# A change to a kernel

A Trainium2 kernel in Tile for eight cores. Each change is traced through the code before it is run; then its result is given, and at the end why.

## The inputs

From the reference program:

~~~python
kernel_name = 'mk_prb_d1_jaxref_r4_e89807'
_drawn_inputs = setup_float32
def setup_float32(seed: int=0):
    np.random.seed(seed)
    _w = jnp.asarray
    def _L0_attn_setup():
        import jax, jax.numpy as jnp
        import numpy as np
        B, T, D, H, R = (1, 1024, 256, 16, 64)
        HD = D // H
        STD = 0.02
        def _low_rank_proj(x, a, b):
            mid = jnp.einsum('btd,hdr->bhtr', x, a)
            return jnp.einsum('bhtr,hrd->bhtd', mid, b)
        key = jax.random.key(0)
        ks = jax.random.split(key, 8)
        return {'hidden_states': jax.random.normal(ks[0], (B, T, D), jnp.float32), 'q_a': STD * jax.random.normal(ks[1], (H, D, R), jnp.float32), 'q_b': STD * jax.random.normal(ks[2], (H, R, HD), jnp.float32), 'k_a': STD * jax.random.normal(ks[3], (H, D, R), jnp.float32), 'k_b': STD * jax.random.normal(ks[4], (H, R, HD), jnp.float32), 'v_w': STD * jax.random.normal(ks[5], (D, D), jnp.float32), 'v_b': jnp.zeros((D,), jnp.float32), 'o_w': STD * jax.random.normal(ks[6], (D, D), jnp.float32), 'o_b': jnp.zeros((D,), jnp.float32)}
    _L0_attn_in = _L0_attn_setup()
    def _L0_ffn_setup():
        import jax, jax.numpy as jnp
        import numpy as np
        N_EXPERT_CAPACITY = 2
        key = jax.random.key(0)
        k1, k2, k3, k4 = jax.random.split(key, 4)
        B, S, D, E, F = (8, 256, 256, 8, 512)
        x = jax.random.normal(k1, (B, S, D), dtype=jnp.float32)
        choice_w = jax.random.uniform(k2, (E, D), dtype=jnp.float32, minval=-1.0, maxval=1.0) * (1.0 / np.sqrt(D))
        w1 = jax.random.uniform(k3, (E, D, F), dtype=jnp.float32, minval=-1.0, maxval=1.0) * (1.0 / np.sqrt(D))
        w2 = jax.random.uniform(k4, (E, F, D), dtype=jnp.float32, minval=-1.0, maxval=1.0) * (1.0 / np.sqrt(F))
        return {'x': x, 'choice_w': choice_w, 'w1': w1, 'w2': w2}
    _L0_ffn_in = _L0_ffn_setup()
    _d = {'L0_attn_hidden_states': _L0_attn_in['hidden_states'], 'L0_attn_q_a': _L0_attn_in['q_a'], 'L0_attn_q_b': _L0_attn_in['q_b'], 'L0_attn_k_a': _L0_attn_in['k_a'], 'L0_attn_k_b': _L0_attn_in['k_b'], 'L0_attn_v_w': _L0_attn_in['v_w'], 'L0_attn_v_b': _L0_attn_in['v_b'], 'L0_attn_o_w': _L0_attn_in['o_w'], 'L0_attn_o_b': _L0_attn_in['o_b'], 'L0_ffn_choice_w': _L0_ffn_in['choice_w'], 'L0_ffn_w1': _L0_ffn_in['w1'], 'L0_ffn_w2': _L0_ffn_in['w2']}
    _x0 = _d['L0_attn_hidden_states']
    _d['L0_attn_hidden_states'] = jax.random.normal(jax.random.fold_in(jax.random.key(0), 1), (16, 512, 256), dtype=_x0.dtype)
    del _x0
    return _d
def setup_float32(seed=0):
    import zlib
    import numpy as np
    out = dict(_drawn_inputs(seed))
    spreads = {'L0_attn_v_b': (0.0, 0.292), 'L0_attn_o_b': (0.0, 0.1)}
    factors = {'L0_attn_q_a': 8.0,
     'L0_attn_q_b': 8.0,
     'L0_attn_k_a': 8.0,
     'L0_attn_k_b': 8.0,
     'L0_attn_v_w': 4.8}
    for name, (base, spread) in spreads.items():
        noise = np.random.default_rng([zlib.crc32(name.encode()), seed]).standard_normal(out[name].shape)
        drawn = base * np.exp(spread * noise) if base else spread * noise
        out[name] = jnp.asarray(drawn.astype(out[name].dtype))
    for name, factor in factors.items():
        out[name] = (out[name] * factor).astype(out[name].dtype)
    return out
def setup_inputs():
    return {k: jnp.asarray(v).astype(jnp.bfloat16) for k, v in setup_float32(0).items()}
~~~

## The kernel

This version passes the check below.

~~~python
from concourse.libnrt import PhysicalAddress
from concourse.replica_groups import get_dma_mask_from_physical, logical_to_physical_core_id
from itertools import chain
import concourse.bass as bass
import concourse.tile as tile
from concourse import mybir
from concourse.masks import make_identity
F32 = mybir.dt.float32
BF = mybir.dt.bfloat16
I32 = mybir.dt.int32
U16 = mybir.dt.uint16
ACT = mybir.ActivationFunctionType
ALU = mybir.AluOpType
AX = mybir.AxisListType
CORES = ("core_a", "core_b", "hbm")
SHIFT = 26.0
def input_shard_spec():
    return {"L0_attn_hidden_states": (CORES, None, None)}
def kernel(tc, ins, outs):
    nc = tc.nc
    V, A, G, PE, SY = nc.vector, nc.scalar, nc.gpsimd, nc.tensor, nc.sync
    x = ins["L0_attn_hidden_states"]
    out = outs[0]
    NB = 2
    with (
        tc.sbuf_pool(name="cst", bufs=1) as cst,
        tc.sbuf_pool(name="wrk", bufs=2) as wrk,
        tc.sbuf_pool(name="ptp", bufs=12) as ptp,
        tc.psum_pool(name="psc", bufs=2) as psc,
        tc.psum_pool(name="psm", bufs=2) as psm,
        tc.psum_pool(name="psy", bufs=1) as psy,
        tc.tile_pool(name="drm", bufs=1, space=bass.MemoryType.DRAM) as drm,
    ):
        def sb(shape, dt, name):
            return cst.tile(shape, dt, name=name)
        early_cm = tc.sbuf_pool(name="early", bufs=1)
        early = early_cm.__enter__()
        def eb(shape, dt, name):
            return early.tile(shape, dt, name=name)
        def mps(shape, dt, name="mps"):
            return psm.tile(shape, dt, name=name, tag="mps")
        epst = sb([128, 1], F32, "epst")
        V.memset(epst[:], 1e-5)
        warm = sb([128, 1], F32, "warm")
        A.activation(warm[:], epst[:], ACT.Sqrt)
        x_sb = sb([128, 8, 256], BF, "x_sb")
        aT = {(nm, g): eb([128, 1, 1024], BF, f"aT{nm}{g}") for nm in "kq" for g in range(2)}
        def load_aT(nm, g):
            src = ins[f"L0_attn_{nm}_a"][:, :, :].flatten().rearrange("(m c) -> m c", c=128)
            SY.dma_start_transpose(out=aT[nm, g][:], in_=src[1024 * g : 1024 * g + 1024, :])
        qb = eb([128, 16, 2, 16], BF, "qb")
        kb = eb([128, 16, 2, 16], BF, "kb")
        G.memset(kb[:], 0.0)
        G.memset(qb[:], 0.0)
        vw = eb([128, 2, 256], BF, "vw")
        owT = sb([128, 2, 256], BF, "owT")
        cw = eb([8, 256], BF, "cw")
        vb = sb([128, 2], BF, "vb")
        ob = sb([128, 256], BF, "ob")
        w1 = sb([128, 8, 2, 512], BF, "w1")
        w2 = sb([128, 8, 4, 256], BF, "w2")
        xv = x[:, :, :].rearrange("b (t p) d -> p (b t) d", p=128)
        SY.dma_start(out=x_sb[:, 0:4], in_=xv[:, 0:4])
        for nm, t_ in (("k", kb), ("q", qb)):
            src = ins[f"L0_attn_{nm}_b"][:, :, :].rearrange("h r e -> r h e")
            for hh in range(2):
                A.dma_start(out=t_[64 * hh : 64 * hh + 64, :, hh], in_=src)
            load_aT(nm, 0)
        SY.dma_start(out=x_sb[:, 4:8], in_=xv[:, 4:8])
        A.dma_start(out=cw[:], in_=ins["L0_ffn_choice_w"][:, :])
        SY.dma_start(out=vw[:], in_=ins["L0_attn_v_w"][:, :].rearrange("(a p) i -> p a i", p=128))
        xT = eb([128, 2, 1024], BF, "xT")
        for b in range(NB):
            SY.dma_start_transpose(out=xT[:, :, 512 * b : 512 * b + 512], in_=x[b])
        load_aT("k", 1)
        load_aT("q", 1)
        SY.dma_start_transpose(out=owT[:], in_=ins["L0_attn_o_w"][:, :])
        with nc.allow_non_contiguous_dma(reason="512-byte bias vector"):
            A.dma_start(out=vb[:], in_=ins["L0_attn_v_b"][:].rearrange("(a p) -> p a", p=128))
        SY.dma_start(out=ob[:], in_=ins["L0_attn_o_b"][:].partition_broadcast(128))
        for e in range(8):
            SY.dma_start(out=w1[:, e], in_=ins["L0_ffn_w1"][e].rearrange("(p h) f -> p h f", h=2))
        SY.dma_start(out=w2[:, 0:4], in_=ins["L0_ffn_w2"][0:4].rearrange("e (a p) d -> p e a d", p=128))
        SY.dma_start(out=w2[:, 4:8], in_=ins["L0_ffn_w2"][4:8].rearrange("e (a p) d -> p e a d", p=128))
        ip_i = sb([128, 1], I32, "ip_i")
        G.iota(ip_i[:], pattern=[[0, 1]], base=0, channel_multiplier=1)
        f_i = eb([128, 32], I32, "f_i")
        G.iota(f_i[:], pattern=[[1, 32]], base=0, channel_multiplier=0)
        wz = eb([128, 512], BF, "wz")
        V.memset(wz[:], 0.0)
        ident = sb([128, 128], BF, "ident")
        make_identity(nc, ident[:])
        tmp_i = sb([128, 1], I32, "tmp_i")
        maskO = sb([128, 1], F32, "maskO")
        maskE = sb([128, 1], F32, "maskE")
        tmp_i3 = sb([128, 1], I32, "tmp_i3")
        head4 = sb([128, 1], F32, "head4")
        mask4 = sb([128, 4], F32, "mask4")
        shb = sb([128, 1], F32, "shb")
        G.memset(shb[:], -SHIFT)
        vpad = sb([128, NB * 4, 16, 32], BF, "vpad")
        identf = sb([128, 128], F32, "identf")
        make_identity(nc, identf[:])
        ones = sb([128, 128], BF, "ones")
        G.memset(ones[:], 1.0)
        se_i = eb([128, 8], I32, "se_i")
        G.iota(se_i[:], pattern=[[-16, 8]], base=0, channel_multiplier=1)
        sel = sb([128, 2, 8], BF, "sel")
        G.memset(sel[:], 0.0)
        iota_p = sb([128, 1], F32, "iota_p")
        tmp_i2 = sb([128, 1], I32, "tmp_i2")
        c1 = sb([128, 1], F32, "c1")
        same8 = eb([128, 32], F32, "same8")
        bd_i = eb([128, 128], I32, "bd_i")
        G.iota(bd_i[:], pattern=[[1, 128]], base=128, channel_multiplier=-1)
        rep16 = sb([128, 128], BF, "rep16")
        cc_i = eb([128, 8], I32, "cc_i")
        G.iota(cc_i[:], pattern=[[1, 8]], base=0, channel_multiplier=0)
        s4 = eb([128, 2], I32, "s4")
        s4f = eb([128, 2], F32, "s4f")
        maskc = sb([128, 8], F32, "maskc")
        gt = sb([128, 8, 8, 2], BF, "gt")
        tk_i = eb([128, 4], I32, "tk_i")
        G.iota(tk_i[:], pattern=[[128, 4]], base=-256, channel_multiplier=1)
        q8 = eb([128, 1], I32, "q8")
        q8f = eb([128, 1], F32, "q8f")
        st = sb([128, 8, 6], F32, "st")
        mv = sb([128, 8, 2], F32, "mv")
        rstd = sb([128, 8], F32, "rstd")
        xn = sb([128, 8, 256], BF, "xn")
        va = sb([128, 8], F32, "va")
        si = sb([128, 8], I32, "si")
        sq = sb([128, 8], F32, "sq")
        def stats(i):
            V.bn_stats(st[:, i], x_sb[:, i])
            V.bn_aggr(mv[:, i], st[:, i])
        def newton(b):
            bs = slice(4 * b, 4 * b + 4)
            V.tensor_scalar(va[:, bs], mv[:, bs, 1], 1e-5, None, ALU.add)
            yield
            V.tensor_scalar(si[:, bs], va[:, bs].bitcast(I32), 1, None, ALU.logical_shift_right)
            yield
            V.tensor_scalar(rstd[:, bs].bitcast(I32), si[:, bs], -1.0, float(0x5F3759DF), ALU.mult, ALU.add)
            yield
            for _ in range(3):
                V.tensor_tensor(sq[:, bs], rstd[:, bs], rstd[:, bs], ALU.mult)
                yield
                V.scalar_tensor_tensor(sq[:, bs], sq[:, bs], -0.5, va[:, bs], ALU.mult, ALU.mult)
                yield
                V.scalar_tensor_tensor(rstd[:, bs], sq[:, bs], 1.5, rstd[:, bs], ALU.add, ALU.mult)
                yield
        def dsl(ap2, H):
            return ap2.rearrange("p (m h) -> p h m", h=2)[:, H]
        xnT = sb([128, 2, 1024], BF, "xnT")
        def xpose(src, dst, b, e0, e1):
            tp = mps([128, 2, 512], BF)
            for i in range(4):
                for H in range(2):
                    PE.transpose(tp[:, H, 128 * i : 128 * i + 128], dsl(src[:, b * 4 + i], H), ident[:])
            sl = slice(512 * b, 512 * b + 512)
            if e0 is e1 is A:
                A.copy(dst[:, :, sl], tp[:])
            else:
                for H, e in enumerate((e0, e1)):
                    if e is A:
                        A.copy(dst[:, H, sl], tp[:, H])
                    else:
                        V.tensor_copy(dst[:, H, sl], tp[:, H])
        WT = {}
        def w_fold(nm, g, tag, eng):
            b_ = kb if nm == "k" else qb
            wp = psy.tile([128, 8, 2, 16], F32, name="wp", tag=tag) if tag else mps([128, 8, 2, 16], F32)
            for h in range(8):
                PE.matmul(
                    wp[:, h],
                    lhsT=aT[nm, g][:, 0, 128 * h : 128 * h + 128],
                    rhs=b_[:, 8 * g + h],
                    start=True, stop=True,
                )
            w_ = sb([128, 2, 8, 16], BF, f"W{nm}{g}")
            src = wp[:].rearrange("p h a e -> p a h e")
            if eng is A:
                A.copy(w_[:], src)
            else:
                V.tensor_copy(w_[:], src)
            for H in range(2):
                WT[nm, g, H] = w_[:, H].rearrange("p h e -> p (h e)")
        qT = sb([128, 2, 1024], BF, "qT")
        kM = sb([128, 4, 2, 1024], BF, "kM")
        MORD = (0, 2, 1, 3)
        def proj_qk(b, g, qeng=None):
            for nm in ("k", "q"):
                pp = mps([128, 512], F32)
                for H in range(2):
                    PE.matmul(pp[:], lhsT=WT[nm, g, H], rhs=xnT[:, H, 512 * b : 512 * b + 512], start=(H == 0), stop=(H == 1))
                sl = slice(512 * b, 512 * b + 512)
                if nm == "q":
                    if qeng is A:
                        A.copy(qT[:, g, sl], pp[:])
                    else:
                        V.tensor_copy(qT[:, g, sl], pp[:])
                else:
                    kt = wrk.tile([128, 512], BF, name="kt")
                    A.copy(kt[:], pp[:])
                    for m in MORD:
                        V.tensor_scalar(kM[:, m, g, sl], kt[:], mask4[:, m : m + 1], None, ALU.mult)
        vT = sb([128, 2, 256], BF, "vT")
        def lps(shape, dt):
            return psy.tile(shape, dt, name="lps", tag="L")
        cwT = sb([128, 2, 8], BF, "cwT")
        sew = sb([128, 8], F32, "sew")
        order = tc.manual_schedule(
            engines={mybir.EngineType.PE, mybir.EngineType.Activation, mybir.EngineType.DVE, mybir.EngineType.Pool}
        )
        order.__enter__()
        V.tensor_scalar(tmp_i[:], ip_i[:], 16, None, ALU.bitwise_and)
        V.tensor_scalar(tmp_i3[:], ip_i[:], 4, 3, ALU.logical_shift_right, ALU.bitwise_and)
        V.tensor_scalar(tmp_i2[:], ip_i[:], 7, None, ALU.bitwise_and)
        V.tensor_scalar(q8[:], ip_i[:], 31, 3, ALU.bitwise_and, ALU.logical_shift_right)
        V.tensor_scalar(f_i[:], f_i[:], 3, None, ALU.logical_shift_right)
        V.tensor_scalar(maskO[:], tmp_i[:], 16.0, None, ALU.is_equal)
        V.tensor_scalar(maskE[:], tmp_i[:], 0.0, None, ALU.is_equal)
        V.tensor_copy(head4[:], tmp_i3[:])
        V.tensor_scalar(c1[:], tmp_i2[:], 1.0, None, ALU.add)
        V.tensor_copy(q8f[:], q8[:])
        for m in range(4):
            V.tensor_scalar(mask4[:, m : m + 1], head4[:], float(m), None, ALU.is_equal)
        V.tensor_scalar(same8[:], f_i[:], q8f[:], None, ALU.is_equal)
        dm = psc.tile([128, 2, 512], F32, name="dm", tag="sc")
        def warmup(n):
            for i in range(n):
                PE.matmul(dm[:, i % 2], lhsT=wz[:, 0:128], rhs=wz[:], start=True, stop=True, skip_group_check=True)
        warmup(10)
        for i in range(4):
            stats(i)
        A.activation(sq[:, 0:4], mv[:, 0:4, 1], ACT.Sqrt, bias=epst[:])
        V.reciprocal(rstd[:, 0:4], sq[:, 0:4])
        A.activation(warm[:], shb[:], ACT.Exp)
        w_fold("k", 0, "Y", A)
        for i in range(4):
            V.tensor_scalar(xn[:, i], x_sb[:, i], mv[:, i, 0:1], rstd[:, i : i + 1], ALU.subtract, ALU.mult)
        warmup(6)
        w_fold("q", 0, "L", A)
        xpose(xn, xnT, 0, A, V)
        proj_qk(0, 0, A)
        row_i = eb([128, 128, 8], I32, "row_i")
        G.iota(row_i[:], pattern=[[1, 128], [0, 8]], base=1, channel_multiplier=0)
        vp2 = vpad[:].rearrange("p t (h par) w -> p (t h) (par w)", par=2)
        G.memset(vp2[:, :, 16:48], 1.0)
        iotaE = sb([128, 128, 8], BF, "iotaE")
        G.tensor_copy(iotaE[:], row_i[:])
        rl = sb([128, 4, 32], F32, "rl")
        yT = sb([128, 2, NB, 512], BF, "yT")
        pts = {}
        Ls = {}
        us = {}
        late_cm = tc.sbuf_pool(name="late", bufs=1, reuse_waits="tile")
        def lb(shape, dt, name):
            return late.tile(shape, dt, name=name)
        units = [(b, g, qd, kind) for g in range(2) for b in range(NB) for kind in range(5) for qd in range(2)]
        def score(i):
            b, g, qd, kind = units[i]
            u = psc.tile([128, 2, 512], F32, name="u", tag="sc")
            pt = ptp.tile([128, 2, 512], BF, name="pt")
            us[i] = u, pt
            if kind < 2:
                items = [(0, kind, 0)]
            elif kind < 4:
                items = [(0, kind - 2, 1), (384, kind - 2, 3)]
            else:
                items = [(0, 0, 2), (256, 1, 2)]
            for c0, par, j in items:
                n = 512 - 128 * j
                for bank in range(2):
                    r = qd + 2 * bank
                    rows = slice(64 * bank, 64 * bank + 64)
                    PE.matmul(
                        u[:, bank, c0 : c0 + n],
                        lhsT=kM[rows, 2 * qd + par, g, 512 * b + 128 * j : 512 * b + 128 * j + 128],
                        rhs=qT[rows, g, 512 * b + 128 * j : 512 * b + 512],
                        start=True, stop=True, skip_group_check=True,
                    )
                    pts[b, g, r, par, j] = (pt, bank, c0)
        def expo(i):
            u, pt = us.pop(i)
            kind = units[i][3]
            A.activation(pt[:], u[:], ACT.Exp, bias=shb[:], scale=0.25)
            if kind < 2:
                aps = [(pt[:, :, 0:128], [[0, 2], [1, 128]])]
            elif kind < 4:
                aps = [(pt[:, :, 0:128], [[0, 2], [1, 128]]), (pt[:, :, 384:512], [[0, 2], [1, 128]])]
            else:
                blk = pt[:].rearrange("p a (c t) -> p a c t", c=2)[:, :, :, 0:128]
                aps = [(blk, [[0, 2], [0, 2], [1, 128]])]
            for blk, pat in aps:
                G.affine_select(out=blk, in_=blk, pattern=pat, compare_op=ALU.is_ge, fill=0.0, base=0, channel_multiplier=-1)
        def av(b, g):
            Y = {}
            for jps in (((0, 0),), ((0, 1),), ((1, 0), (3, 0)), ((1, 1), (3, 1)), ((2, 0), (2, 1))):
                for j, par in jps:
                    if j == 0:
                        Y[par] = psy.tile([128, 512], F32, name="Y", tag="YL"[par])
                    for r in range(4):
                        pt, bank, c0 = pts[b, g, r, par, j]
                        n = 512 - 128 * j
                        PE.matmul(
                            Y[par][32 * r : 32 * r + 32, 128 * j : 512],
                            lhsT=vpad[:, b * 4 + j, g * 8 + 2 * r + par],
                            rhs=pt[:, bank, c0 : c0 + n],
                            start=(j == 0), stop=(j == 2), skip_group_check=True,
                        )
                yield
            Ya = [wrk.tile([128, 512], BF, name=f"Ya{par}") for par in range(2)]
            A.copy(Ya[0][:], Y[0][:])
            V.tensor_copy(Ya[1][:], Y[1][:])
            yield
            ltp = mps([128, 4, 8], F32)
            for t in range(4):
                for par in range(2):
                    PE.matmul(ltp[:, t], lhsT=Ya[par][:, 128 * t : 128 * t + 128], rhs=sel[:, par], start=(par == 0), stop=(par == 1))
            rr = rl[:, 2 * b + g]
            V.reciprocal(rr, ltp[:].rearrange("p t c -> p (t c)"))
            rlb = wrk.tile([128, 4, 8, 16], BF, name="rlb")
            V.tensor_copy(rlb[:].rearrange("p t c e -> p (t c) e"), rr[:, :, None].to_broadcast([128, 32, 16]))
            yu = wrk.tile([128, 512], BF, name="yu")
            V.tensor_scalar(yu[:], Ya[1][:], maskO[:], None, ALU.mult)
            V.scalar_tensor_tensor(yu[:], Ya[0][:], maskE[:], yu[:], ALU.mult, ALU.add)
            yield
            R = mps([128, 512], F32)
            for t in range(4):
                PE.matmul(R[:, 128 * t : 128 * t + 128], lhsT=rlb[:, t].rearrange("p c e -> p (c e)"), rhs=ident[:], start=True, stop=True)
            V.tensor_tensor(yT[:, g, b], yu[:], R[:], ALU.mult)
            yield
        def g_vT():
            tpv = mps([128, 4, 128], BF)
            for H in range(2):
                for a in range(2):
                    PE.transpose(tpv[:, H * 2 + a], dsl(vw[:, a], H), ident[:])
            yield
            V.tensor_copy(vT[:].rearrange("p h (a o) -> p (h a) o", a=2), tpv[:])
        def g_w(nm):
            w_fold(nm, 1, None, V)
            yield
        def g_proj_v(b):
            for s2 in range(2):
                pp = mps([128, 2, 256], F32)
                for s in range(2):
                    t = b * 4 + s2 * 2 + s
                    for H in range(2):
                        PE.matmul(pp[:, s], lhsT=xnT[:, H, 128 * t : 128 * t + 128], rhs=vT[:, H], start=(H == 0), stop=(H == 1))
                t0 = b * 4 + s2 * 2
                src = pp[:].rearrange("p s (hp par e) -> p (s hp) par e", par=2, e=16)
                dst = vpad[:, t0 : t0 + 2].rearrange("p s (hp par) w -> p (s hp) (par w)", par=2)
                for par in range(2):
                    V.tensor_copy(dst[:, :, par * 48 : par * 48 + 16], src[:, :, par])
                yield
        def g_proj_qk(b, g):
            sl = slice(512 * b, 512 * b + 512)
            for nm in ("k", "q"):
                with tc.high_priority():
                    pp = mps([128, 512], F32)
                    for H in range(2):
                        PE.matmul(pp[:], lhsT=WT[nm, g, H], rhs=xnT[:, H, sl], start=(H == 0), stop=(H == 1))
                yield
                with tc.high_priority():
                    if nm == "q":
                        V.tensor_copy(qT[:, g, sl], pp[:])
                    else:
                        kt = wrk.tile([128, 512], BF, name="kt")
                        A.copy(kt[:], pp[:])
                        for m in MORD:
                            V.tensor_scalar(kM[:, m, g, sl], kt[:], mask4[:, m : m + 1], None, ALU.mult)
        def g_xnT1():
            tp = mps([128, 2, 512], BF)
            for i in range(4):
                for H in range(2):
                    PE.transpose(tp[:, H, 128 * i : 128 * i + 128], dsl(xn[:, 4 + i], H), ident[:])
            yield
            V.tensor_copy(xnT[:, :, 512:1024], tp[:])
        lg = eb([128, 8, 8], F32, "lg")
        t1 = eb([128, 8, 8], F32, "t1")
        m8 = sb([128, 8], F32, "m8")
        s8 = sb([128, 8], F32, "s8")
        prob = eb([128, 8, 8], F32, "prob")
        prep = eb([128, 4, 16, 8], F32, "prep")
        VV = eb([128, 512], F32, "VV")
        lo = sb([128, 1], F32, "lo")
        thr = sb([128, 1], F32, "thr")
        base = sb([128, 1], F32, "base")
        cnt = sb([128, 1], F32, "cnt")
        cnt32 = eb([128, 32], F32, "cnt32")
        junk32 = eb([128, 32], F32, "junk32")
        npz = sb([128, 1], F32, "npz")
        junk = eb([128, 512], BF, "junk")
        msk = eb([128, 512], F32, "msk")
        cum = eb([128, 512], F32, "cum")
        zer = eb([128, 512], BF, "zer")
        pos = eb([128, 512], BF, "pos")
        posT = sb([128, 4, 16], BF, "posT")
        posd = drm.tile([128, 512], BF, name="posd")
        def g_router():
            for i in range(4, 8):
                stats(i)
            tpc = lps([128, 2, 8], BF)
            for c in range(2):
                PE.transpose(tpc[:, c], cw[:, 128 * c : 128 * c + 128], ident[0:8, 0:8])
            V.tensor_copy(cwT[:], tpc[:])
            yield
            rp = lps([128, 9, 8], F32)
            for c in range(2):
                PE.matmul(rp[:, 8], lhsT=ones[:], rhs=cwT[:, c], start=(c == 0), stop=(c == 1))
            for i in range(4):
                for c in range(2):
                    PE.matmul(rp[:, i], lhsT=xT[:, c, 128 * i : 128 * i + 128], rhs=cwT[:, c], start=(c == 0), stop=(c == 1))
            n1 = newton(1)
            for _ in range(6):
                next(n1)
            yield
            for i in range(4, 8):
                for c in range(2):
                    PE.matmul(rp[:, i], lhsT=xT[:, c, 128 * i : 128 * i + 128], rhs=cwT[:, c], start=(c == 0), stop=(c == 1))
            next(n1)
            V.tensor_copy(sew[:], rp[:, 8])
            next(n1)
            V.tensor_tensor(t1[:], mv[:, :, 0:1].to_broadcast([128, 8, 8]), sew[:, None, :].to_broadcast([128, 8, 8]), ALU.mult)
            next(n1)
            V.tensor_tensor(lg[:], rp[:, 0:8], t1[:], ALU.subtract)
            for _ in n1:
                pass
            V.tensor_tensor(lg[:], lg[:], rstd[:, :, None].to_broadcast([128, 8, 8]), ALU.mult)
            for i in range(4, 6):
                V.tensor_scalar(xn[:, i], x_sb[:, i], mv[:, i, 0:1], rstd[:, i : i + 1], ALU.subtract, ALU.mult)
            V.tensor_reduce(m8[:], lg[:], AX.X, ALU.max)
            for i in range(6, 8):
                V.tensor_scalar(xn[:, i], x_sb[:, i], mv[:, i, 0:1], rstd[:, i : i + 1], ALU.subtract, ALU.mult)
            V.tensor_tensor(lg[:], lg[:], m8[:, :, None].to_broadcast([128, 8, 8]), ALU.subtract)
            yield
            A.activation(lg[:], lg[:], ACT.Exp)
            yield
            V.tensor_reduce(s8[:], lg[:], AX.X, ALU.add)
            V.reciprocal(s8[:], s8[:])
            V.tensor_tensor(prob[:], lg[:], s8[:, :, None].to_broadcast([128, 8, 8]), ALU.mult)
            pv = prob[:].rearrange("p (b t) e -> p t b e", b=2)
            for t in range(4):
                V.tensor_copy(prep[:, t].rearrange("p (b e) k -> p b e k", b=2), pv[:, t][:, :, :, None].to_broadcast([128, 2, 8, 8]))
            V.tensor_copy(gt[:, :, :, 0], prob[:])
            yield
            vps = lps([128, 512], F32)
            for t in range(4):
                PE.transpose(vps[:, 128 * t : 128 * t + 128], prep[:, t].rearrange("p r k -> p (r k)"), identf[:])
            V.tensor_copy(VV[:], vps[:])
            w = 1.0 / 9.0
            V.memset(lo[:], 0.0)
            V.tensor_scalar(thr[:], c1[:], w, lo[:], ALU.mult, ALU.add)
            yield
            NIT = 8
            for it in range(NIT):
                V.tensor_scalar(junk[:], VV[:], thr[:], None, ALU.is_ge, ALU.add, accum_out=cnt[:])
                yield
                V.transpose(cnt32[:], cnt[:].to_broadcast([128, 32]))
                V.scalar_tensor_tensor(junk32[:], cnt32[:], 127.5, same8[:], ALU.is_ge, ALU.mult, accum_out=npz[:])
                if it < NIT - 1:
                    V.tensor_scalar(base[:], c1[:], w / 9.0, lo[:], ALU.mult, ALU.add)
                    V.scalar_tensor_tensor(thr[:], npz[:], w, base[:], ALU.mult, ALU.add)
                V.scalar_tensor_tensor(lo[:], npz[:], w, lo[:], ALU.mult, ALU.add)
                w = w / 9.0
                yield
            V.tensor_scalar(msk[:], VV[:], lo[:], None, ALU.is_ge)
            V.tensor_tensor_scan(cum[:], msk[:], zer[:], 0.0, ALU.add, ALU.add)
            V.tensor_tensor(pos[:], cum[:], msk[:], ALU.mult)
            SY.dma_start(out=posd[:], in_=pos[:])
            yield
            ptps = mps([128, 4, 128], BF)
            for t in range(4):
                PE.transpose(ptps[:, t], pos[:, 128 * t : 128 * t + 128], ident[:])
            V.tensor_copy(posT[:], ptps[:].rearrange("p t (r k) -> p t r k", k=8)[:, :, :, 0])
            yield
        gsb = sb([128, 16], F32, "gsb")
        hTs = {}
        ohT = sb([128, 16, 512], BF, "ohT")
        def g_dispatch(b):
            oh = wrk.tile([128, 4, 128, 8], BF, name="oh", bufs=1)
            for t in range(4):
                V.tensor_tensor(oh[:, t], iotaE[:], posT[:, t, None, b * 8 : b * 8 + 8].to_broadcast([128, 128, 8]), ALU.is_equal)
                if t % 2:
                    yield
            gp = mps([128, 8, 2], F32)
            for e in range(8):
                for t in range(4):
                    PE.matmul(gp[:, e], lhsT=oh[:, t, :, e], rhs=gt[:, b * 4 + t, e], start=(t == 0), stop=(t == 3))
                if e == 3:
                    yield
            V.tensor_copy(gsb[:, b * 8 : b * 8 + 8], gp[:, :, 0])
            tc8 = wrk.tile([128, 8, 8], BF, name="tc8")
            V.tensor_tensor(tc8[:], gp[:, :, 1:2].to_broadcast([128, 8, 8]), maskc[:, None, :].to_broadcast([128, 8, 8]), ALU.mult)
            yield
            ip = mps([128, 64], F32)
            PE.matmul(ip[:], lhsT=rep16[:], rhs=tc8[:].rearrange("p e c -> p (e c)"), start=True, stop=True)
            idx = wrk.tile([128, 64], U16, name="idx")
            V.tensor_scalar(idx[:], ip[:], 256.0, 2.0, ALU.add, ALU.mult)
            yield
            for q in range(2):
                G.indirect_copy(
                    xin[:, b, 4 * q : 4 * q + 4].rearrange("p e s h -> p (e s) h"),
                    xnI[:, b],
                    idx[:, 32 * q : 32 * q + 32],
                    True,
                )
            yield
        def g_h(e):
            hT = late.tile([128, 4, 256], BF, name=f"hT{e}")
            hp = psc.tile([128, 4, 256], F32, name="hp", tag="sc")
            for f in range(4):
                for H in range(2):
                    PE.matmul(hp[:, f], lhsT=w1[:, e, H, 128 * f : 128 * f + 128], rhs=xin[:, :, e, :, H], start=(H == 0), stop=(H == 1))
            yield
            A.activation(hT[:], hp[:], ACT.Silu)
            hTs[e] = hT
        bias = sb([128, 256], F32, "bias")
        xb = sb([128, 8, 256], F32, "xb")
        def g_bias():
            vbb = wrk.tile([128, 2, 128], BF, name="vbb", bufs=1)
            V.tensor_copy(vbb[:], vb[:, :, None].to_broadcast([128, 2, 128]))
            yield
            bps = mps([128, 256], F32)
            for gi in range(2):
                PE.matmul(bps[:], lhsT=vbb[:, gi], rhs=owT[:, gi], start=(gi == 0), stop=(gi == 1))
            V.tensor_tensor(bias[:], bps[:], ob[:], ALU.add)
            yield
        def g_ohT():
            def bc(c):
                t_ = wrk.tile([128, 4, 512], BF, name="posbc")
                SY.dma_start(out=t_[:], in_=posd[:].rearrange("(r k) t -> r k t", k=8)[4 * c : 4 * c + 4, 0].partition_broadcast(128))
                return t_
            nxt = [bc(0), bc(1)]
            yield
            for c in range(4):
                cur = nxt.pop(0)
                for i in range(4):
                    V.tensor_scalar(ohT[:, 4 * c + i], cur[:, i], iota_p[:], None, ALU.is_equal)
                    if i == 1:
                        yield
                if c < 2:
                    nxt.append(bc(c + 2))
                yield
        def g_const():
            V.tensor_scalar(iota_p[:], ip_i[:], 1.0, None, ALU.add)
            for par in range(2):
                V.tensor_scalar(sel[:, par, par::2], se_i[:, par::2], 16.0 - 32.0 * par, None, ALU.is_equal)
            V.tensor_scalar(bd_i[:], bd_i[:], 15, None, ALU.bitwise_and)
            V.tensor_scalar(rep16[:], bd_i[:], 0.0, None, ALU.is_equal)
            yield
            V.tensor_scalar(s4[:, 0:1], ip_i[:], 4, None, ALU.logical_shift_right)
            V.tensor_copy(s4f[:, 0:1], s4[:, 0:1])
            V.tensor_scalar(maskc[:], cc_i[:], s4f[:, 0:1], None, ALU.is_equal)
            V.tensor_copy(gt[:, :, :, 1].rearrange("p (b t) e -> p b t e", b=2), tk_i[:, None, :, None].to_broadcast([128, 2, 4, 8]))
            yield
        G.memset(zer[:], 0.0)
        xnI = sb([128, 2, 512, 2], BF, "xnI")
        def steps(gen, at):
            return [gen, list(at)]
        router = g_router()
        its = [8, 9, 11, 13, 15, 16, 18, 19]
        pqk = {10: steps(g_proj_qk(1, 0), [6, 7, 7]), 20: steps(g_proj_qk(0, 1), [13, 14, 15]), 30: steps(g_proj_qk(1, 1), [20, 21, 22])}
        last = steps(av(1, 1), [34, 36, 38, 39])
        plan = [
            steps(router, [0, 1, 2, 3, 4, 5, 6] + its + [20, 22]),
            steps(g_vT(), [1, 2]),
            pqk[10],
            pqk[20],
            pqk[30],
            steps(g_xnT1(), [4, 5]),
            steps(g_proj_v(0), [3, 6]),
            steps(g_proj_v(1), [9, 10]),
            steps(chain(g_w("k"), g_w("q")), [10, 11]),
            steps(av(0, 0), [8, 9, 10, 11, 12, 12, 14, 17]),
            steps(av(1, 0), [14, 15, 17, 19, 21, 21, 23, 26]),
            steps(av(0, 1), [24, 25, 27, 29, 31, 31, 33, 36]),
            last,
            steps(g_const(), [10, 17]),
            steps(g_bias(), [20, 22]),
            steps(router, its),
            steps(g_dispatch(0), [23, 24, 26, 27, 29, 30]),
            steps(g_dispatch(1), [28, 29, 31, 32, 34, 35]),
        ]
        score(0)
        for i in range(40):
            if i + 1 in pqk:
                for _ in pqk[i + 1][0]:
                    pass
            if i + 1 < 40:
                score(i + 1)
            expo(i)
            if i == 22:
                for _ in router:
                    pass
                early_cm.__exit__(None, None, None)
                late = late_cm.__enter__()
                xin = lb([128, 2, 8, 128, 2], BF, "xin")
            if i in (8, 10):
                b = i // 2 - 4
                G.tensor_copy(xnI[:, b], xnT[:, :, 512 * b : 512 * b + 512].rearrange("p h t -> p t h"))
            for gen, at in plan:
                for _ in range(at.count(i)):
                    next(gen, None)
        for gen, _ in plan:
            if gen is not last[0]:
                for _ in gen:
                    pass
        for i in range(8):
            G.tensor_tensor(xb[:, i], x_sb[:, i], bias[:], ALU.add)
        hs = chain(*[g_h(e) for e in range(8)])
        next(hs)
        for _ in last[0]:
            next(hs, None)
        for _ in hs:
            pass
        order.__exit__(None, None, None)
        for _ in g_ohT():
            pass
        every = [w1[:, 2 * i : 2 * i + 2].rearrange("p e h f -> p (e h f)").rearrange("p (r d) -> p r d", r=8) for i in range(4)]
        every += [t_.rearrange("p g t -> p (g t)").rearrange("p (r d) -> p r d", r=8) for t_ in (qT[:], kM[:, 0], kM[:, 1], kM[:, 2])]
        mine = [lb([128, 256], BF, f"mine{i}") for i in range(8)]
        y = lb([128, 8, 2, 256], BF, "y")
        outv = out[:, :, :].rearrange("(r b) (t p) d -> b t p r d", b=2, p=128)
        with tc.collective(replica_groups=[list(range(8))], shared_outs=[w1[:], qT[:], kM[:]], sems=8) as cc:
            for b in range(NB):
                for eh in range(2):
                    yp = psc.tile([128, 4, 256], F32, name="yp", tag="sc")
                    for e4 in range(4):
                        e = eh * 4 + e4
                        for f in range(4):
                            PE.matmul(yp[:, e4], lhsT=hTs[e][:, f, 128 * b : 128 * b + 128], rhs=w2[:, e, f], start=(f == 0), stop=(f == 3))
                    for e4 in range(4):
                        e = eh * 4 + e4
                        g_ = gsb[:, b * 8 + e : b * 8 + e + 1]
                        A.activation(y[:, e, b], yp[:, e4], ACT.Copy, scale=g_)
                for t in range(4):
                    i = b * 4 + t
                    op = mps([128, 256], F32)
                    for g in range(2):
                        PE.matmul(op[:], lhsT=yT[:, g, b, 128 * t : 128 * t + 128], rhs=owT[:, g], start=(g == 0), stop=False)
                    for e in range(8):
                        PE.matmul(op[:], lhsT=ohT[:, b * 8 + e, 128 * t : 128 * t + 128], rhs=y[:, e, b], start=False, stop=(e == 7))
                    V.tensor_tensor(mine[i][:], op[:], xb[:, i], ALU.add)
            for arm in tc.SwitchCoreId([mybir.EngineType.Pool, mybir.EngineType.SP], n=128):
                rank = arm.logical % 8
                node = arm.pa.node_id
                root = PhysicalAddress.from_phys(logical_to_physical_core_id(arm.logical - rank, node), node_id=node)
                for i in range(8):
                    cc.remote_dma(
                        every[i][:, rank], mine[i][:], remote_sem=cc.sems[i], pid=root.pnc, routing_id=root.rid,
                        dma_engine_mask=get_dma_mask_from_physical(int(arm), root.phys),
                    )
                if rank == 0:
                    for i in range(8):
                        n = 0
                        for r in range(8):
                            src = logical_to_physical_core_id(arm.logical + r, node)
                            n += get_dma_mask_from_physical(src, root.phys).bit_count()
                        cc.wait_inc(cc.sems[i], n, acquire=[every[i]])
                        SY.dma_start(out=outv[i // 4, i % 4], in_=every[i])
        late_cm.__exit__(None, None, None)
~~~

## The check

Each version is built for the chip and then run in the instruction-level simulator with its race detector on. The run must end, and the outputs must be finite and agree with the reference within bounds. A version can fail by a data race, a semaphore race, a deadlock, NaN or inf, wrong values, a read of memory that it has not written, or a refusal by the build. The simulator fills memory that was never written with NaN and refuses most reads of bytes that still belong to an earlier tile. Tile gives a tile its slot at its first write; tiles of one tag take their slots in the order in which the code first writes them, while other ready work may be reordered; a deadlock over slots is found when the kernel is built. The race detector takes semaphore waits and drains, with what follows from them, as order. Queue order serves between TensorE's matmuls and transposes, except in the row-tile case below; on another engine it does not order a compute instruction's write after an earlier compute instruction's read, whatever the distance. It also counts as data races, when nothing orders them, two engines on one PSUM bank and 32-partition quadrant, reads included; two matmuls from different row tiles of one tiling mode into one bank and quadrant; and two Pool instructions in which different Q7 cores both read or both write the same 16 partitions, the cores being counted from each operand's start partition. A wait on an engine's compute instruction covers its earlier compute instructions. Most reads of SBUF or PSUM bytes last written under another tensor's name are refused, padding included.

## Change 1, to the kernel above

~~~diff
--- before.py
+++ after.py
@@ -351,8 +351,7 @@
                 t0 = b * 4 + s2 * 2
                 src = pp[:].rearrange("p s (hp par e) -> p (s hp) par e", par=2, e=16)
                 dst = vpad[:, t0 : t0 + 2].rearrange("p s (hp par) w -> p (s hp) (par w)", par=2)
-                for par in range(2):
-                    V.tensor_copy(dst[:, :, par * 48 : par * 48 + 16], src[:, :, par])
+                V.tensor_copy(dst.rearrange("p x (c e) -> p x c e", c=4)[:, :, 0::3], src)
                 yield
         def g_proj_qk(b, g):
             sl = slice(512 * b, 512 * b + 512)
@@ -369,7 +368,10 @@
                         kt = wrk.tile([128, 512], BF, name="kt")
                         A.copy(kt[:], pp[:])
                         for m in MORD:
-                            V.tensor_scalar(kM[:, m, g, sl], kt[:], mask4[:, m : m + 1], None, ALU.mult)
+                            if g == 1 and m in (1, 3):
+                                G.tensor_tensor(kM[:, m, g, sl], kt[:], mask4[:, m : m + 1].to_broadcast([128, 512]), ALU.mult)
+                            else:
+                                V.tensor_scalar(kM[:, m, g, sl], kt[:], mask4[:, m : m + 1], None, ALU.mult)
         def g_xnT1():
             tp = mps([128, 2, 512], BF)
             for i in range(4):
@@ -560,28 +562,28 @@
         def steps(gen, at):
             return [gen, list(at)]
         router = g_router()
-        its = [8, 9, 11, 13, 15, 16, 18, 19]
-        pqk = {10: steps(g_proj_qk(1, 0), [6, 7, 7]), 20: steps(g_proj_qk(0, 1), [13, 14, 15]), 30: steps(g_proj_qk(1, 1), [20, 21, 22])}
+        its = [11, 13, 14, 16, 18, 19, 21, 23]
+        pqk = {10: steps(g_proj_qk(1, 0), [6, 7, 7]), 20: steps(g_proj_qk(0, 1), [13, 15, 16]), 30: steps(g_proj_qk(1, 1), [22, 24, 25])}
         last = steps(av(1, 1), [34, 36, 38, 39])
         plan = [
-            steps(router, [0, 1, 2, 3, 4, 5, 6] + its + [20, 22]),
-            steps(g_vT(), [1, 2]),
+            steps(g_vT(), [0, 0]),
+            steps(router, [0, 1, 2, 6, 7, 9, 10]),
             pqk[10],
             pqk[20],
             pqk[30],
             steps(g_xnT1(), [4, 5]),
             steps(g_proj_v(0), [3, 6]),
-            steps(g_proj_v(1), [9, 10]),
-            steps(chain(g_w("k"), g_w("q")), [10, 11]),
+            steps(g_proj_v(1), [11, 12]),
+            steps(chain(g_w("k"), g_w("q")), [9, 10]),
             steps(av(0, 0), [8, 9, 10, 11, 12, 12, 14, 17]),
             steps(av(1, 0), [14, 15, 17, 19, 21, 21, 23, 26]),
             steps(av(0, 1), [24, 25, 27, 29, 31, 31, 33, 36]),
             last,
-            steps(g_const(), [10, 17]),
+            steps(g_const(), [12, 20]),
             steps(g_bias(), [20, 22]),
-            steps(router, its),
-            steps(g_dispatch(0), [23, 24, 26, 27, 29, 30]),
-            steps(g_dispatch(1), [28, 29, 31, 32, 34, 35]),
+            steps(router, [u for u in its for _ in range(2)] + [25, 27]),
+            steps(g_dispatch(0), [28, 29, 31, 32, 34, 35]),
+            steps(g_dispatch(1), [32, 33, 35, 36, 38, 39]),
         ]
         score(0)
         for i in range(40):
@@ -591,18 +593,18 @@
             if i + 1 < 40:
                 score(i + 1)
             expo(i)
-            if i == 22:
-                for _ in router:
-                    pass
-                early_cm.__exit__(None, None, None)
-                late = late_cm.__enter__()
-                xin = lb([128, 2, 8, 128, 2], BF, "xin")
             if i in (8, 10):
                 b = i // 2 - 4
                 G.tensor_copy(xnI[:, b], xnT[:, :, 512 * b : 512 * b + 512].rearrange("p h t -> p t h"))
             for gen, at in plan:
                 for _ in range(at.count(i)):
                     next(gen, None)
+            if i == 27:
+                for _ in router:
+                    pass
+                early_cm.__exit__(None, None, None)
+                late = late_cm.__enter__()
+                xin = lb([128, 2, 8, 128, 2], BF, "xin")
         for gen, _ in plan:
             if gen is not last[0]:
                 for _ in gen:
~~~

### Trace

1. Hunks in order.
   - `g_proj_v`: two strided copies into `vpad` become one, over `c` = 0 and 3.
   - `g_proj_qk`: for `g == 1` and m in (1, 3), the `kM` write moves from V to G. It reads `kt` (BF) and `mask4` (F32, broadcast).
   - Plan: `its`, pqk[20] and pqk[30], `g_vT`, the router, `g_proj_v(1)`, the g=1 folds, `g_const` and both dispatches get new units. This touches tags `mps` (2 slots), `L` (1) and `oh` (1).
   - The early/late pool switch moves from before the plan at i = 22 to after the plan at i = 27.

2. Merged copy. Do the addresses match the old ones? `dst` is [128, 16, 64] with row step 64, because two tiles of 512 elements merge as 2 x 8 rows. Splitting 64 as c=4, e=16 and taking `0::3` gives c = 0 and 3, so offsets 0 and 48. The old copies used `par * 48`, also 0 and 48. `src` is [128, 16, 2, 16] and the destination is [128, 16, 2, 16]. One PSUM input goes to SBUF on VectorE with three free dims; `w_fold` copies with that many. The ones at 16:48 from `G.memset(vp2[:, :, 16:48], 1.0)` are untouched. Identical result.

3. The Pool multiply. Legal operands? `kt`, `mask4` and `kM` all lie in SBUF, so the Trainium skill's ban on GpSimd touching PSUM is not met. In the same program `G.tensor_tensor(xb[:, i], x_sb[:, i], bias[:], ALU.add)` mixes BF and F32 inputs. The mask is 0 or 1, so the product is exact.
   - Q7 cores: every operand starts at partition 0 and spans 128, as do the neighbouring `affine_select` blocks and the `xnI` copies. Each core therefore meets only its own 16 partitions.
   - `kM` m=1,3 at g=1 is fresh. Its readers are `score(20..39)`. `if i + 1 in pqk` drains pqk[20] before `score(20)` and pqk[30] before `score(30)`, so the writes are traced first and Tile adds the waits. `kt` has two slots, and its release counts the G readers too.
   - The collective lists `kM[:]` in `shared_outs`. The PE scores that read these writes come after them, and the collective follows all of that. Nothing open here.

4. Router counts. Yields: six up to `thr`, sixteen for eight iterations, then posd, then posT: 24. The first list holds 7 nexts: i = 0, 1, 2, 6, 7, 9, 10. The seventh is the count of it 0. The doubled `its` give nexts 8 to 23: at 11, it 0 second half and it 1 first half; at 16 (nexts 14, 15), it 3 second half and it 4 first half; at 23, it 7 second half and then msk/cum/pos/posd. At 25 next 24 makes posT; at 27 the generator ends. posT at 25 precedes dispatch(0) at 28.

5. Does the router feed others in time? `xn[:, 4..7]` is written in next 3 at i = 2; `g_xnT1` transposes at 4 and copies at 5; pqk[10] starts at 6. `gt[..., 0]` comes at 7 and `gt[..., 1]` at 20, both before `gp` at 31. `vT` is finished at i = 0 (two nexts), ahead of `g_proj_v(0)` at 3. The vpad half for b=1 is written at 11 and 12, before av(1,0) at 14. Folds for g=1 land at 9 and 10, before 13. All in order.

6. `g_const` at 12 and 20: `sel` is first read by `ltp` of av(0,0). That generator's nexts are 8, 9, 10, 11, 12, 12, 14, 17; the seventh, at 14, holds `ltp`. So `sel` is set at 12, two units ahead. `rep16` (12) and `maskc` (20) are needed from 32 on. `iota_p` is needed only in `g_ohT`. Nothing reads a mere memset value.

7. Tag `L`, one slot. `vps` now falls at i = 9, the unit in which av(0,0)'s second next allocates `Y[1]` in `L`. Can Y[1] come before vps and close a cycle? In `plan` the router entry stands ahead of av(0,0). Within that one next, `V.tensor_copy(VV[:], vps[:])` follows the transposes. So vps is written and read before Y[1] is first written, and PE waits only on an earlier V instruction. `tpc` (0) and `rp` (1 to 2) are closed earlier. Y[1] is read at 12, and av(1,0) asks for L at 15. No cycle.

8. Tag `mps`, two slots: open intervals by hand.
   - 0: tpv, closed. 4–5: xnT1 tp. 6: k pp opens, pv0 opens and closes; 7: k read, q opened and read.
   - 9, 10: folds, closed at once. 11, 12: pv1, closed.
   - 13: k open; 14: ltp opens and closes; 15: k read, q open; 16: q read; 17: R.
   - 22: k open, bps opens and closes; 23: ltp opens and closes; 24: k read, q open; 25: q read first, then ptps; 26: R.
   - 31: gp open; 32: read. 33: ltp. 34: ip. 35: gp(1) open; 36: av(0,1) R opens and closes, then gp(1) is finished and read. 38: ip.
   Never more than two are open. If slots were to rotate strictly, ltp at 23 would want k's slot. Its reader `A.copy(kt[:], pp[:])` is on ACT after expo(24), which needs only score(24), issued on PE before ltp. That frees it as well.

9. `oh`, `bufs=1`. dispatch(1) first writes it at 32, where dispatch(0) also runs its last oh matmuls (e 4..7). dispatch(0) precedes dispatch(1) in `plan`, so the release is traced first. V's `gsb` copy already waits on those matmuls. Fine, though with no slack left.

10. Early/late switch. Which early tiles are used past i = 27? `vw` ends at 0, `aT`/`kb`/`qb` at 10, `se_i`/`bd_i` at 12, `cc_i`/`tk_i`/`s4f` at 20. Router tiles end at 25, with `pos` also read by the posd DMA at 23. The first late tile, `xin`, is written at 35 by dispatch(0)'s `indirect_copy`, after `lb(...)` binds the name at 27. `hT` tiles come later still. Tile tracks the DMA's read of `pos` before reuse. How `reuse_waits="tile"` is built is not printed, but the same call served the earlier switch point with the same kinds of readers.

11. The pt slots: the av units are unchanged, so the twelve-slot rotation keeps its old readers and order. `psc` gains no new user. Dispatch(1) ends at 39, before `next(hs)` reads `xin`.

12. Weighing: no fault found. The riskiest new access is vps against Y[1] in the single `L` slot at i = 9, closed by the router entry preceding `steps(av(0, 0), ...)` with the VV copy in the same step. Next is the Pool write of `kM`, closed by the drain under `if i + 1 in pqk`. The forecast is a pass, with a small remainder for slot or pool effects not printed.

Verdict before the run: it passes the check (chance of passing: 89 in 100).

### Result

The version passed the check.

## Why change 1 passed

A near version deadlocked:

~~~text
concourse.bass_interp.DeadlockException: Deadlock detected!
Tile mps_486 (needed by I-487, InstMatmult from kernel.py::362) is waiting for a slot of tag 'mps' (without tag= or offset=, a tile's tag is its name) of pool 'psm' (bufs=2); all of that tag's slots are held by mps_365, mps_458.
If the tiles on a line above must be live at the same time, raise bufs= for their tag or give some of them another tag.
Core 0, ins I-488, InstMatmult from kernel.py::362 deadlocked waiting for instruction I-487, InstMatmult from kernel.py::362 to start in instruction I-488
[cut]
~~~

From that version to this one:

~~~diff
--- before.py
+++ after.py
@@ -567,10 +567,10 @@
         last = steps(av(1, 1), [34, 36, 38, 39])
         plan = [
-            steps(g_vT(), [0]),
+            steps(g_vT(), [0, 0]),
             steps(router, [0, 1, 2, 6, 7, 9, 10]),
             pqk[10],
             pqk[20],
             pqk[30],
-            steps(g_xnT1(), [4]),
+            steps(g_xnT1(), [4, 5]),
             steps(g_proj_v(0), [3, 6]),
             steps(g_proj_v(1), [11, 12]),
~~~

The change packs the `mps` tag tightly, and that is where it could most easily have broken. The pool `psm` has two slots, and a slot returns only after the tile's last reader. In `g_vT` and `g_xnT1` that reader is a copy after the `yield`, so each generator needs two `next` calls. This version gives them: `[0, 0]` copies `tpv` out in unit 0, and `[4, 5]` copies `tp` out in unit 5, before `pqk[10]` asks for its first `pp` in unit 6.

The near version listed `[0]` and `[4]`. Both copies were then traced only in the drain after the loop, and the order of PE and VectorE is fixed by `tc.manual_schedule`. The message shows `mps_486`, needed by a matmul (I-487), waiting while `mps_365` and `mps_458` hold both slots. By the hunk headers, line 362 is the `PE.matmul` of `g_proj_qk`, so `mps_486` is a `pp` there. The k `pp` of `g_proj_qk(1, 0)` is the first tile of the tag asked for while `tpv` and `tp` are both open, so these two are the holders. The copies stand behind VectorE work that needs later PE work, so the wait closes on itself.

The rule comes from the task's statement of the check and the message: a slot deadlock is found at build. No program arises, so nothing reaches a chip. The schedule on a chip is not run.

The trace in hindsight. The forecast was right. Step 8 decided it, with step 5: tpv closed in unit 0, tp in units 4–5, never more than two open; the recount agrees, though the list omits `g_proj_v(0)`'s closed tile in unit 3. Step 6, "Nothing reads a mere memset value", is false: for each `par`, the columns outside `par::2` of `sel` keep the memset 0.0 and `ltp` reads them. Step 8, `expo(24)` "needs only score(24)", is false: its `pt` also needs the slot of unit 12's tile, read by av(1,0) in unit 15; no harm. Step 8's strict rotation is a supposition. Step 10 leans on the unprinted `reuse_waits="tile"`; the pass settles that for this build and simulator run.

To carry over. When a plan of generator steps is re-timed under a fixed engine order, count the `next` calls each generator gets, and check that the copy that empties its PSUM tile is traced before a further tile of that tag exceeds `bufs`.
